# A change to a kernel

A Trainium2 kernel in raw Bass. Each change is traced through the code before it is run; then its result is given, and at the end why.

## The inputs

From the reference program:

~~~python
kernel_name = 'mk_flamingo_gated_d1_seqx_r2_8cf811'
~~~

The reference program's inputs, by name, type and shape:

~~~text
x: float32 [2, 2048, 512]
ctx_1024: float32 [2, 77, 512]
mask_BxS_ff1: float32 [2, 2048]
mask_BxS2_ik0: int32 [2, 77]
g_xattn: float32 [1]
g_ffn: float32 [1]
L0_xattn_Ws: float32 [512, 512]
L0_xattn_W: float32 [512, 512]
L0_xattn_w: float32 [512, 1]
L0_xattn_b: float32 [1, 512]
L0_xattn_Wcw: float32 [1, 512]
L0_xattn_bcw: float32 [1]
L0_xattn_Wcb: float32 [1, 512]
L0_xattn_bcb: float32 [1]
L0_ffn_clip_x: float32 [1]
L0_ffn_clip_down: float32 [1]
L0_ffn_w_gate: float32 [1408, 512]
L0_ffn_w_up: float32 [1408, 512]
L0_ffn_w_down: float32 [512, 1408]
~~~

## The kernel

This version passes the check below. Parts that the changes do not touch are left out, as marked.

~~~python
import math
import concourse.bass as bass
from concourse import mybir
from contextlib import ExitStack
def flamingo_gated_block(nc, x, ctx_in, q_mask, g_xattn, g_ffn, Ws, W, w, b, Wcw, bcw, Wcb, bcb,
                         clip_x, clip_down, w_gate, w_up, w_down, out, h_spill):
    f32 = mybir.dt.float32
    bf16 = mybir.dt.bfloat16
    i32 = mybir.dt.int32
    i16 = mybir.dt.int16
    ALU = mybir.AluOpType
    ACT = mybir.ActivationFunctionType
    AX = mybir.AxisListType.X
    B, S, D = x.shape
    T = ctx_in.shape[1]
    I = w_gate.shape[0]
    P = 128
    TILES = B * S // P
    BT = S // P
    EC = D // P
# ... lines 21 to 28 left out
    QMAX = 127.0
    MAGIC = 12582912.0
    XSLOT = 7
    STAGE = EC * T
    PIECES = 3 * STAGE
    PER_B, LAST = STAGE, 2 * STAGE
    WIDTH = (S, S - 512, 512)
# ... lines 36 to 108 stand in the diff
    GB = -(-T // JT)
    assert S == Q4 * 512 and B == 2 and D == Q4 * P and T <= 32 * KG
# ... lines 111 to 114 left out
    with stack:
        def sb(name, shape, dt=f32):
            return stack.enter_context(nc.sbuf_tensor(name, shape, dt))
        def sem(name):
            return stack.enter_context(nc.semaphore(name))
        big = sb("big", [P, SLOTS * IC * 512])
        h_slots = big[:, :].rearrange("p (s i r) -> p s i r", s=SLOTS, i=IC)
        h_int = big[:, :].bitcast(i16).rearrange("p (s i j r) -> p s i j r", s=SLOTS, i=IC, j=4)
        R0 = NSLOT * SLOT
# ... lines 124 to 130 stand in the diff
        feat = big[:, F0:Z0].rearrange("p (s c) -> p s c", s=2)
        rho_sb = big[:, Z0:Z0 + KG * 512].rearrange("p (k c) -> p k c", k=KG)
# ... lines 133 to 141 left out
        late = wd[:, :, :].rearrange("p i d -> p (i d)").bitcast(f32)
        FIT = EC * I // D
        def x_first(i):
            return early[:, i * D:(i + 1) * D] if i < FIT else late[:, (i - FIT) * D:(i - FIT + 1) * D]
        aux = sb("aux", [P, 7680])
# ... lines 147 to 149 left out
        wq_sb = aux[:, 5504:5504 + I // 2].bitcast(bf16)
        txtT = aux[:, 4096:4096 + EC * B * T].rearrange("p (k n) -> p k n", k=EC)
        wcb_bc = aux[:, 4736:4736 + 2 * EC * P].rearrange("p (c k m) -> p c k m", c=2, k=EC)
        prod_last = aux[:, 6272:6272 + 2 * Q4 * JT * GB].rearrange("p (c t n) -> p c t n", c=2, t=Q4)
        prod = aux[:, 6272:6272 + 2 * Q4 * KG * 32].rearrange("p (c t n) -> p c t n", c=2, t=Q4)
# ... lines 155 to 158 left out
        xres = [aux[:, c:c + D] for c in (3072, 2048, 2560, 0, 512, 1024, 1536)]
        x1 = aux[:, 3584:5632].rearrange("p (s c) -> p s c", s=4)
        sg = aux[:, 4608:5632].rearrange("p (s c) -> p s c", s=2)
# ... lines 162 to 167 stand in the diff
        atxt = sb("atxt", [P, EC, B * T])
        crow = sb("crow", [P, 2, B, KG * 32])
# ... lines 170 to 183 stand in the diff
        cols16 = sb("cols16", [P, 4, EC])
        wcol, bcol, cwcol = cols16[:, 0, :], cols16[:, 1, :], cols16[:, 2:4, :]
# ... lines 186 to 229 left out
        wq_ready = sem("wq_ready")
# ... lines 231 to 246 left out
        cols_ready = sem("cols_ready")
# ... lines 248 to 252 left out
        scored = sem("scored")
        y_scaled = sem("y_scaled")
        gates_ready = sem("gates_ready")
        xn_transposed = sem("xn_transposed")
# ... lines 257 to 259 left out
        max_ready = sem("max_ready")
# ... lines 261 to 263 left out
        masks_step = sem("masks_step")
        text_clamped = sem("text_clamped")
        ctab_ready = sem("ctab_ready")
        table_step = sem("table_step")
        coef_ready = sem("coef_ready")
        slide_ready = sem("slide_ready")
        e_raw = sem("e_raw")
# ... lines 271 to 277 stand in the diff
        soft_done = sem("soft_done")
        ws_ready = sem("ws_ready")
# ... lines 280 to 292 left out
        wc_spread = sem("wc_spread")
# ... lines 294 to 311 left out
        scol_ready = sem("scol_ready")
# ... lines 313 to 318 left out
        def later(at):
            return at + 3
        BEHIND = 12
        def place(p):
            u = UNIT_OF[p - LAST]
            col = (u + 1) % NSLOT * SLOT + (p - UNITS[u][0]) * 512
            return slice(col, col + 512)
        def free_at(p):
# ... lines 327 to 331 left out
            first, n = UNITS[u - NSLOT]
            return first + min(n, p + 1 - UNITS[u][0])
        def slot(a):
# ... lines 335 to 345 stand in the diff
        MAX1_AT = {at + 2: i for at, i in NORM_AT.items()}
        TRANS_AT = {at + BEHIND: i for at, i in NORM_AT.items()}
        COPY_AT = {later(at): i for at, i in TRANS_AT.items()}
        FEATS, FEAT_AT = [], {}
        for ph in range(B * EC):
            turns = {3: (-17, -9, 16, 26), 4: (10, 22, 34, 52), 5: (20, 30, 40, 50)}.get(ph, (10, 20, 30, 40))
            for part in range(Q4 if ph < EC + 2 else Q4 - 1):
# ... lines 353 to 355 left out
                FEATS.append((ph // EC, ph % EC, part, ph % 2, part * 512))
        for k in range(2):
            for i in range(EC):
# ... lines 359 to 374 stand in the diff
        WT_BYTES = [16 if kind == "d" else 32 for kind, _ in JOBS]
        RHO_AT = {PER_B + k: (0, k) for k in range(KG)}
        RHO_AT.update({LAST + 30 + 4 * k: (1, k) for k in range(KG)})
        TSCORE_AT = {PER_B + at: (0, c) for c, at in enumerate((18, 22, 50, 56))}
        TSCORE_AT.update({LAST + at: (1, c) for c, at in enumerate((46, 52, 100, 112))})
        SHIFT_AT = {PER_B + at: (0, c) for c, at in enumerate((22, 27, 54, 60))}
        SHIFT_AT.update({LAST + at: (1, c) for c, at in enumerate((84, 96, 140, 152))})
        EXP_AT = {at + BEHIND + 4: f for at, f in SHIFT_AT.items() if at < LAST}
        EXP_AFTER = {UNIT_OF[at - LAST] + 1: f for at, f in SHIFT_AT.items() if at >= LAST}
# ... lines 384 to 390 stand in the diff
            sp.dma_start(out_rows[(4 * rb + j) * P:(4 * rb + j + 1) * P, :], y[:, n % 3, :])\
              .then_inc(out_stored[n % 3], 16)
        @block.sync
        def _(sp):
            def x_pair(g):
                for i in (2 * g, 2 * g + 1):
                    sp.dma_start(x_first(i), x_rows[i * P:(i + 1) * P, :]).then_inc(x_in[g], 16)
            x_pair(0)
            x_pair(1)
            sp.dma_start(w_sb[:, :, 0:P], W.rearrange("(k p) e -> p k e", p=P)[:, :, 0:P]).then_inc(w_in[0], 16)
            sp.dma_start(ws_sb[:, :, 0:P], Ws.rearrange("(k p) e -> p k e", p=P)[:, :, 0:P]).then_inc(ws_in[0], 16)
# ... lines 402 to 408 left out
            def weight_in(job):
                kind, row = JOBS[job]
# ... lines 411 to 420 left out
            for p in range(LAST):
                if p in STATS_AT:
                    i = STATS_AT[p]
                    sp.wait_ge(stats_ready, BT + i + 1)
                    x_again(i + 4)
                if p in MAX1_AT and MAX1_AT[p] + 4 < BT:
                    i = MAX1_AT[p]
                    sp.wait_ge(max_ready, i + 1)
                    sp.wait_ge(xn_transposed, BT + i + 1)
                    x_again(i + 4)
                if p in QUANT_AT and QUANT_AT[p][1] == 3 and QUANT_AT[p][0] + 1 < NJOB:
                    sp.wait_ge(wq_ready, QUANT_AT[p][0] + 1)
                    weight_in(QUANT_AT[p][0] + 1)
            sp.wait_ge(max_ready, BT)
            sp.wait_ge(xn_transposed, TILES)
            def transpose_in(n):
                rb, j = n // 4, n % 4
                sp.wait_ge(xq_ready, n + 1)
                if n > 4:
                    sp.wait_ge(xqT_in, 16 * (n - 4))
                if rb >= 2 and j == 0:
                    sp.wait_ge(up_done, IC * (rb - 1))
                sp.dma_start_transpose(xqT[:, rb % 2, :, j * P:(j + 1) * P], xq[:, n % 2, :]).then_inc(xqT_in, 16)
            for n in range(TILES):
                if n >= 3:
                    sp.wait_ge(xu_ready, n - 2)
                sp.dma_start(xt[:, n % 3, :], x_rows[n * P:(n + 1) * P, :]).then_inc(xt_in[n % 3], 16)
# ... lines 448 to 488 left out
        def _(pool):
# ... lines 490 to 497 left out
            nc.gpsimd.memset(bcast[:, :], 1.0).then_inc(consts_one, 1)
            nc.gpsimd.memset(xslide, 0.0).then_inc(consts_one, 1)
# ... lines 500 to 505 stand in the diff
                for k in range(KG):
                    n = min(32, T - 32 * k)
# ... lines 508 to 514 left out
            def clamp_text(e):
                pool.wait_ge(atxt_ready, e + 1)
# ... lines 517 to 579 stand in the diff
            for c, src in enumerate((b, Wcw, Wcb)):
                act.dma_start(rows16[EC * (c + 1):EC * (c + 2), :], src.rearrange("o (k p) -> (o k) p", p=P))\
# ... lines 582 to 584 left out
            def copy_first(i):
                act.wait_ge(xn_transposed, i + 1)
                nc.scalar.activation(xnT[:, :, i * P:(i + 1) * P], bank(TB[i % 2]).rearrange("p (k c) -> p k c", k=EC),
                                     ACT.Identity).then_inc(xnT_ready, 1)
            def copy_feat_first(part):
# ... lines 590 to 595 stand in the diff
                cols = slice(part * 512, (part + 1) * 512)
                for t in range(t0, t1):
# ... lines 598 to 609 left out
            nc.scalar.activation(atxt[:, 0, :], bank(AB[0])[:, 0:B * T], ACT.Identity, bias=bcol[:, 0:1])\
              .then_inc(atxt_ready, 1)
# ... lines 612 to 617 stand in the diff
            early_tanh(1, 0, FIRST)
            copy_feat_first(2)
            early_tanh(2, 0, FIRST)
            held = ring[:, FIRST * S:EARLY * S].rearrange("p (t r) -> p t r", t=EARLY - FIRST)
            act.wait_ge(half_sums, EARLY - FIRST)
            nc.scalar.activation(held[:, :, 0:S // 2], held[:, :, 0:S // 2], ACT.Tanh)
            early_tanh(Q4 - 1, 0, FIRST)
            act.wait_ge(half_sums, 2 * (EARLY - FIRST))
            nc.scalar.activation(held[:, :, S // 2:S], held[:, :, S // 2:S], ACT.Tanh).then_inc(early_done, EARLY - FIRST)
            act.wait_ge(scal_in, 96)
            nc.scalar.activation(tg[:, :], scal[:, 0:2], ACT.Tanh)
            nc.scalar.activation(sig[:, :], scal[:, 2:4], ACT.Exp, scale=-1.0).then_inc(gates_ready, 1)
            def exp_scores(bt, c):
# ... lines 631 to 652 stand in the diff
                    exp_scores(*EXP_AT[p])
                if p in ACT_NO:
                    _, ph, t = PLAN[p]
                    a, bt, e = ACT_NO[p], ph // EC, ph % EC
                    if p == FIRST_ACT[ph]:
                        act.wait_ge(feat_ready, feats_for(ph))
                        act.wait_ge(atxt_ready, e + 1)
                    act.wait_ge(scored, slot_free(a))
                    nc.scalar.activation(slot(a)[:, 0:WIDTH[bt]], feat[:, ph % 2, 0:WIDTH[bt]], ACT.Tanh,
                                         bias=atxt[:, e, bt * T + t:bt * T + t + 1]).then_inc(tanh_done, 1)
            for u, (first, n) in enumerate(UNITS):
                at = (u + 1) % NSLOT * SLOT
# ... lines 665 to 678 left out
            def scale_x(n):
# ... lines 680 to 682 left out
                nc.scalar.activation(xu[:, n % 2, :], xt[:, n % 3, :], ACT.Identity, bias=beta[:, n:n + 1],
                                     scale=alpha[:, n:n + 1]).then_inc(xu_ready, 1)
# ... lines 685 to 729 left out
        def _(dve):
# ... lines 731 to 773 left out
            def row_max(buf, i):
                dve.wait_ge(xn_ready, i + 1)
                return v.tensor_reduce(mxn[:, i:i + 1], buf, AX, ALU.max, apply_absolute_value=True)
# ... lines 777 to 804 left out
            def half_sum(half):
                rows = slice(half * S // 2, (half + 1) * S // 2)
# ... lines 807 to 814 left out
            move(feat[:, 0, 3 * 512:S], bank(FB[1])).then_inc(feat_ready, 1)
            dve.wait_ge(feat_ready, 4)
            half_sum(1)
            def masks():
# ... lines 819 to 821 left out
                for part in range(Q4):
                    rows = slice(32 * part, 32 * part + T - 32 * full)
                    v.tensor_scalar(negm[rows, full:KG, :], maski[rows, full:KG, :], -NEG, NEG, ALU.mult, ALU.add)
                for j in range(JT):
# ... lines 826 to 838 stand in the diff
                home, col = LAST_FEAT[e]
                dve.wait_ge(scored, free_at(p))
                v.tensor_scalar(ring[:, place(p)], feat[:, home, col:col + 512], atxt[:, e, T + t:T + t + 1], None,
                                ALU.add).then_inc(sums_ready, 1)
# ... lines 843 to 854 stand in the diff
                    v.scalar_tensor_tensor(d, d, co[k], e, ALU.add, ALU.mult).then_inc(poly_step, 1)
                dve.wait_ge(poly_step, 4 * g + 3)
                v.tensor_scalar(d, d, co[0], None, ALU.add).then_inc(poly_step, 1)
            def x_recip(g):
                d = poly[g % 2][:, 0:WIDTH[PHASE_OF[g] // EC]]
# ... lines 860 to 875 stand in the diff
                v.tensor_copy(xnT[:, :, i * P:(i + 1) * P], bank(TB[i % 2]).rearrange("p (k c) -> p k c", k=EC))\
                 .then_inc(xnT_ready, 1)
            def copy_feat(n):
                _, _, _, home, col = FEATS[n]
                dve.wait_ge(projected, n + 1)
                move(feat[:, home, col:col + 512], bank(FB[n % 2])).then_inc(feat_ready, 1)
            def soft_rho(bt, k):
                dve.wait_ge(scored, PER_B * (bt + 1))
# ... lines 884 to 929 left out
            def quantise_weights(job, step):
                kind, row = JOBS[job]
                parts, width = (1, I) if kind == "d" else (2, 2 * D)
                lead = 4 * job
                part = width // parts
                whole = wstage[:, 0:width]
# ... lines 936 to 939 left out
                elif step == 1:
                    dve.wait_ge(wt_step, lead + 1)
                    v.tensor_scalar(wsc[:, 0:parts], wsc[:, 0:parts], 1.0 / QMAX, None, ALU.mult).then_inc(wt_step, 1)
# ... lines 943 to 949 left out
                    last.then_inc(wt_step, 1)
                else:
# ... lines 952 to 976 stand in the diff
                    text_bias(BIAS_AT[p])
                if p == later(CROW_AT):
# ... lines 979 to 981 left out
                if p == later(CROW_AT) + 1:
# ... lines 983 to 990 stand in the diff
                    stats_of(xs[:, i % 4, :], BT + i)
                if p in CHAIN_AT:
                    k = CHAIN_AT[p]
                    dve.wait_ge(stats_ready, TILES)
# ... lines 995 to 997 left out
                if p in NORM_AT:
                    i = NORM_AT[p]
                    dve.wait_ge(xs_in[i % 4], 16 * (BT // 4 + i // 4 + 1))
# ... lines 1001 to 1020 left out
                if p == MSTD_AT:
# ... lines 1022 to 1035 left out
                    v.tensor_scalar(sig[:, :], sig[:, :], 1.0, None, ALU.add).then_inc(mstd_step, 1)
                    dve.wait_ge(mstd_step, 5)
# ... lines 1038 to 1045 stand in the diff
                        if kind == "poly":
                            x_poly(g)
# ... lines 1048 to 1051 left out
                if p == LAST:
                    dve.wait_ge(feat_ready, len(FEATS))
# ... lines 1054 to 1145 left out
        def _(pe):
# ... lines 1147 to 1210 left out
            def score(p):
# ... lines 1212 to 1219 left out
                else:
                    if PLAN[p][0] == "act":
                        _, ph, t = PLAN[p]
                        bt, k, g = ph // EC, t // 32, t % 32
                        rows = wslide[:, ph % EC, 31 - g:63 - g]
# ... lines 1225 to 1227 left out
                        else:
                            pe.wait_ge(tanh_done, ACT_NO[p] + 1)
                            piece = slot(ACT_NO[p])
                    else:
# ... lines 1232 to 1239 stand in the diff
                        rows = xslide[:, n % 2, m, XPAD - 4 * j:XPAD - 4 * j + 32]
                        piece = terms[m - 1] if m else poly[n % 2]
# ... lines 1242 to 1247 left out
                last.then_inc(scored, 1)
# ... lines 1249 to 1261 left out
            def transpose_weights(job, half):
                kind, _ = JOBS[job]
# ... lines 1264 to 1277 left out
            for p in range(PIECES):
# ... lines 1279 to 1302 left out
                if p == SD_AT + BEHIND:
                    pe.wait_ge(sd_spread, 1)
                    for j in range(EC):
# ... lines 1306 to 1316 stand in the diff
                if p == UNITS[-3][0]:
                    keep_warm(30, 0)
# ... lines 1319 to 1323 left out
            nc.tensor.transpose(bank(6)[:, 0:P], bcast[:, :], ident[:, :]).then_inc(max_transposed, 1)
# ... lines 1325 to 1336 left out
            def first_rows(t):
                pe.wait_ge(xqT_ready, t + 1)
                cols = slice(t * P, (t + 1) * P)
# ... lines 1340 to 1384 left out
def kernel(**inputs):
# ... lines 1386 to 1391 left out
    for name in _INS:
        a = _np.ascontiguousarray(inputs[name])
        arrays[f"in_{name}_dram"] = a
        args.append(nc.dram_tensor(f"in_{name}_dram", a.shape, _mybir.dt.from_np(a.dtype), kind="ExternalInput").ap())
# ... lines 1396 to 1402 left out
~~~

## The check

Each version is built for the chip and then run in the instruction-level simulator with its race detector on. The run must end, and the outputs must be finite and agree with the reference within bounds. A version can fail by a data race, a semaphore race, a deadlock, NaN or inf, wrong values, a read of memory that it has not written, or a refusal by the build. The simulator fills memory that was never written with NaN and refuses most reads of bytes that still belong to an earlier tile.

## Change 1, to the kernel above

~~~diff
--- before.py
+++ after.py
@@ -36,73 +36,21 @@
     SLOT, NSLOT = 3 * S, 3
     EARLY, FIRST = 9, 6
     PHASES = B * EC
-    GROUPS = (3, 4, 4, 2, 4, 4, 4, 1)
+    GROUPS = (3, 4, 3, 4, 4, 4, 4, 3)
     LIMIT = 10.5
     NG = sum(GROUPS)
     GMAX = max(GROUPS)
     GROUP0 = [sum(GROUPS[:ph]) for ph in range(PHASES + 1)]
     T0 = 4 * GROUPS[0]
-    def make_plan():
-        step, work = (1.91, 1.49), (28.0, 21.5)
-        spread, lag, turn = (1.15, 1.08), 2.0, 6.0
-        acts, terms, exps, ops = [], [], [], []
-        clock, free = 0.0, 8.0
-        ends = []
-        for ph in range(PHASES):
-            bt = ph // EC
-            for t in range(4 * GROUPS[ph], T):
-                if len(acts) >= EARLY:
-                    clock += step[bt]
-                acts.append((bt, clock, ("act", ph, t)))
-            if ph % EC == EC - 1:
-                ends.append(clock)
-        for ph in range(PHASES):
-            bt = ph // EC
-            exps.append((free, ph))
-            free += turn
-            for j in range(GROUPS[ph]):
-                one = work[bt] * spread[bt]
-                ops.append((free, "poly", GROUP0[ph] + j))
-                ops.append((free + 0.29 * one, "recip", GROUP0[ph] + j))
-                for m in range(4):
-                    done = free + (0.76 + 0.08 * m) * one
-                    if m:
-                        ops.append((done - 0.08 * one, m, GROUP0[ph] + j))
-                    at = min(done + lag, ends[bt] - 0.01 * (4 * (GROUPS[ph] - j) - m))
-                    if bt:
-                        at = max(at, ends[0] + 0.01 * (4 * j + m + 1))
-                    terms.append((bt, at, ("term", GROUP0[ph] + j, m)))
-                free += one
-        items = sorted(acts + terms, key=lambda a: a[:2])
-        times = [at for _, at, _ in items]
-        def key(at):
-            return next((p for p, when in enumerate(times) if when >= at), len(times) - 1)
-        return [what for _, _, what in items], {key(at): ph for at, ph in exps}, [(key(at), k, g) for at, k, g in ops]
-    PLAN, EXP_E_AT, X_OPS = make_plan()
-    assert len(PLAN) == LAST and all(k[0] == "act" for k in PLAN[:EARLY]) and len(EXP_E_AT) == PHASES
-    ACT_NO, POS, FIRST_ACT, ACTS_TO = {}, {}, {}, [0] * (PHASES + 1)
-    OPENS = {}
-    for p, what in enumerate(PLAN):
-        if what[0] == "act":
-            _, ph, t = what
-            FIRST_ACT.setdefault(ph, p)
-            if p >= EARLY:
-                ACT_NO[p] = len(ACT_NO)
-            ACTS_TO[ph + 1] = len(ACT_NO)
-            OPENS.setdefault((ph // EC, t // 32), p)
-        else:
-            _, g, m = what
-            POS[g, m] = p
-            OPENS.setdefault((next(ph for ph in range(PHASES) if GROUP0[ph + 1] > g) // EC, 0), p)
-    ACT_AT = {a: p for p, a in ACT_NO.items()}
-    NACT = len(ACT_NO)
     PHASE_OF = [ph for ph in range(PHASES) for _ in range(GROUPS[ph])]
+    POOLED = [g + 1 < NG and PHASE_OF[g] // EC == PHASE_OF[g + 1] // EC for g in range(NG)]
+    POOLED_TO = [sum(POOLED[:g]) for g in range(NG + 1)]
+    TAILS_TO = [g - POOLED_TO[g] for g in range(NG + 1)]
     UNITS = []
     for n in [12] * (STAGE // 12) + [4] * 2:
         UNITS.append((LAST + sum(u[1] for u in UNITS), n))
     UNIT_OF = [u for u, (_, n) in enumerate(UNITS) for _ in range(n)]
     assert len(UNIT_OF) == STAGE
-    assert all(p < POS[g, 0 if k in ("poly", "recip") else k] for p, k, g in X_OPS)
     KG = -(-T // 32)
     Q4 = 4
     JT = 4
@@ -124,7 +72,6 @@
         ring = big[:, 0:R0]
         poly = [ring[:, k * S:(k + 1) * S] for k in (3, 4)]
         terms = [ring[:, k * S:(k + 1) * S] for k in (5, 6, 7)]
-        E = ring[:, 8 * S:9 * S]
         F0 = R0 + EC * S
         xnT = big[:, R0:F0].rearrange("p (k c) -> p k c", k=EC)
         Z0 = F0 + 2 * S
@@ -162,6 +109,9 @@
         xq = aux[:, 5632:6144].bitcast(bf16).rearrange("p (s c) -> p s c", s=2)
         y = aux[:, 5632:7168].rearrange("p (s c) -> p s c", s=3)
         scol = aux[:, 7168:7680]
+        E_HOME = [ring[:, 8 * S:9 * S], late[:, 0:S]] * 2 + [ring[:, 8 * S:9 * S], aux[:, 2048:4096]] * 2
+        coef = aux[:, 7040:7040 + PHASES * 4 * GMAX].rearrange("p (s m g) -> p s m g", s=PHASES, m=4)
+        wterm = aux[:, 7168:7168 + PHASES * 16 * GMAX].rearrange("p (s m g i) -> p s m g i", s=PHASES, m=4, g=GMAX)
         ident = sb("ident", [P, P])
         identb = sb("identb", [P, P], bf16)
         bcast = sb("bcast", [P, P])
@@ -170,14 +120,13 @@
         wslide = sb("wslide", [P, EC, 63])
         crow_last = sb("crow_last", [P, 2, JT, GB])
         ctab = sb("ctab", [P, EC, B, 4 * GMAX])
-        cpair = sb("cpair", [P, 2, GMAX, 2])
-        coef = sb("coef", [P, 2, 4, GMAX])
-        wterm = aux[:, 7040:7040 + 32 * GMAX].rearrange("p (s m g i) -> p s m g i", s=2, m=4, g=GMAX)
+        cpair = sb("cpair", [P, 2, EC, GMAX, 2])
         XPAD = 4 * GMAX - 4
         xflat = sb("xflat", [P, 8 * (XPAD + 32)])
         xslide = xflat[:, :].rearrange("p (s m c) -> p s m c", s=2, m=4)
         wneg = sb("wneg", [P, EC])
         wsum = sb("wsum", [P, EC])
+        wsum_to = sb("wsum_to", [P, PHASES])
         mask_last = sb("mask_last", [P, 1], i32)
         neg_last = sb("neg_last", [P, 1])
         rows16 = sb("rows16", [4 * EC, P])
@@ -271,7 +220,10 @@
         e_ready = sem("e_ready")
         poly_step = sem("poly_step")
         recip_ready = sem("recip_ready")
-        term_ready = sem("term_ready")
+        lead_ready = sem("lead_ready")
+        tail_ready = sem("tail_ready")
+        pooled_ready = sem("pooled_ready")
+        first_done = sem("first_done")
         tanh_done = sem("tanh_done")
         shifted = sem("shifted")
         exp_done = sem("exp_done")
@@ -335,11 +287,11 @@
             return ring[:, a % 3 * S:(a % 3 + 1) * S]
         def slot_free(a):
             return ACT_AT[a - 3] + 1 if a >= 3 else a + 1
-        MAX0_AT = {EARLY + i // 4: [j for j in range(BT) if j // 4 == i // 4] for i in range(BT)}
-        TEXT_AT = {10 + 14 * (e - 1): e for e in range(1, EC)}
+        MAX0_AT = {30 + 2 * i: i for i in range(BT)}
+        TEXT_AT = {10 + 6 * (e - 1): e for e in range(1, EC)}
         BIAS_AT = {later(at): e for at, e in TEXT_AT.items()}
-        CTAB_AT = 55
-        SPREAD_AT, CROW_AT, MASK_AT = 13, 27, 10
+        CTAB_AT = 34
+        CROW_AT, MASK_AT = 27, 10
         STATS_AT = {84 + 4 * i: i for i in range(BT)}
         CHAIN_AT = {148 + 2 * k: k for k in range(2)}
         NORM_AT = {172 + 6 * i: i for i in range(BT)}
@@ -359,16 +311,11 @@
                 FEAT_AT[(B * EC - 1) * T + 10 + 12 * k + 2 * i] = len(FEATS), i
             FEATS.append((1, 2 + k, Q4 - 1, 0, k * 512))
         LAST_FEAT = ((0, 3 * 512), (1, 3 * 512), (0, 0), (0, 512))
-        FEAT_COPY_AT = {}
-        for at, (f, k) in FEAT_AT.items():
-            if k == EC - 1:
-                ph = FEATS[f][0] * EC + FEATS[f][1] if f < len(FEATS) - 2 else PHASES
-                FEAT_COPY_AT.setdefault(max(later(at), FIRST_ACT.get(ph - 1, 0) + 2), []).append((f, ph))
         def feats_for(ph):
             return sum(bt * EC + e <= ph for bt, e, part, _, _ in FEATS[:-2])
         JOBS = [("gu", i) for i in range(IC)] + [("d", i) for i in range(EC)]
         NJOB = len(JOBS)
-        JOB_AT = (59, 75, 91, 107, 123, 179, 204, 229, 262, 276, 290, 400, 430, 460, 490)
+        JOB_AT = (50, 66, 100, 125, 268, 286, 396, 412, 428, 444, 460, 474, 488, 502, 516)
         QUANT_AT = {at + k: (job, k) for job, at in enumerate(JOB_AT) for k in range(4)}
         WT_AT = {at + 3 + BEHIND + h: (job, h) for job, at in enumerate(JOB_AT) for h in range(2)}
         WCOPY_AT = {later(at + 4 + BEHIND): job for job, at in enumerate(JOB_AT)}
@@ -384,7 +331,105 @@
         SUMS_AT = {PER_B + at: (0, c) for c, at in enumerate((46, 52, 78, 84))}
         SUMS_AT.update({LAST + at: (1, c) for c, at in enumerate((180, 204, 228, 252))})
         ROWQ = (Q4, Q4 - 1)
-        MSTD_AT, SD_AT = 520, 530
+        MSTD_AT, SD_AT, SCOL_AT = 520, 536, LAST + 4
+        EXP_E_AT = {13: 0}
+        for ph in range(1, PHASES):
+            fed = max(at for at, (n, k) in FEAT_AT.items() if n == feats_for(ph) - 1)
+            EXP_E_AT[later(fed) + 8] = ph
+        EXP_P = {ph: p for p, ph in EXP_E_AT.items()}
+        def make_plan():
+            step, exp_e, clamp = (1.91, 1.49), (1.9, 1.5), (1.25, 1.0)
+            poly, recip, prod, pooled = (8.4, 6.5), (12.9, 9.75), (2.25, 1.75), (5.7, 4.4)
+            lag, clock, free, pool_free = 2.5, 0.0, 8.0, 0.0
+            acts, terms, ops, ends, starts = [], [], [], [], []
+            for ph in range(PHASES):
+                bt = ph // EC
+                starts.append(clock)
+                clock += exp_e[bt]
+                for t in range(4 * GROUPS[ph], T):
+                    if len(acts) >= EARLY:
+                        clock += step[bt]
+                    acts.append((bt, clock, ("act", ph, t)))
+                if ph % EC == EC - 1:
+                    ends.append(clock)
+            starts.append(clock)
+            def when(p):
+                ph, skip = p // T, EARLY if p < T else 0
+                return starts[ph] + (starts[ph + 1] - starts[ph]) * (p % T - skip) / (T - skip)
+            tables = ((MAX0_AT, 0.62), (BIAS_AT, 0.35), (STATS_AT, 0.62), (NORM_AT, 0.48), (MAX1_AT, 0.62), (COPY_AT, 0.63),
+                      ({later(at): n for at, (n, k) in FEAT_AT.items() if k == EC - 1}, 0.63), (CHAIN_AT, 1.6),
+                      (QUANT_AT, 0.95), (WCOPY_AT, 0.7), (RHO_AT, 0.7), (SHIFT_AT, 1.1), (SUMS_AT, 3.4))
+            chores = sorted((when(p), cost) for table, cost in tables for p in table if EARLY <= p < LAST)
+            def run(cost):
+                nonlocal free
+                while chores and chores[0][0] <= free:
+                    free += chores.pop(0)[1]
+                at, free = free, free + cost
+                return at
+            for g in range(NG):
+                ph = PHASE_OF[g]
+                bt = ph // EC
+                first = g == GROUP0[ph]
+                if first:
+                    while chores and chores[0][0] <= when(EXP_P[ph]) + 4.0:
+                        free = max(free, chores[0][0]) + chores.pop(0)[1]
+                    free = max(free, when(EXP_P[ph]) + 4.0)
+                ops.append((run(poly[bt] + (clamp[bt] if first else 0.0)), "poly", g))
+                if bt and ends[0] - recip[bt] - 1.0 < free < ends[0] + 3.5:
+                    while chores and chores[0][0] <= ends[0] + 3.5:
+                        free = max(free, chores[0][0]) + chores.pop(0)[1]
+                    free = max(free, ends[0] + 3.5)
+                ops.append((run(recip[bt]), "recip", g))
+                if g and POOLED[g - 1]:
+                    for m in (2, 3):
+                        pool_free = max(pool_free, ops[-1][0]) + pooled[PHASE_OF[g - 1] // EC]
+                        terms.append([pool_free + lag, g - 1, m])
+                terms.append([free + lag, g, 0])
+                for m in (1,) if POOLED[g] else (1, 2, 3):
+                    ops.append((run(prod[bt]), m, g))
+                    terms.append([free + lag, g, m])
+            terms.sort(key=lambda a: (a[1], a[2]))
+            for n, (at, g, m) in enumerate(terms):
+                bt = PHASE_OF[g] // EC
+                left = 4 * (GROUP0[EC * (bt + 1)] - g) - m
+                at = min(at, ends[bt] - 0.01 * left)
+                if bt:
+                    at = max(at, ends[0] + 0.01 * (4 * (g - GROUP0[EC]) + m + 1))
+                terms[n] = (bt, at, ("term", g, m))
+            items = sorted(acts + terms, key=lambda a: a[:2])
+            times = [at for _, at, _ in items]
+            def key(at):
+                return next((p for p, late_at in enumerate(times) if late_at >= at), len(times) - 1)
+            return [what for _, _, what in items], [(key(at), k, g) for at, k, g in ops]
+        PLAN, X_OPS = make_plan()
+        assert len(PLAN) == LAST and all(k[0] == "act" for k in PLAN[:EARLY])
+        ACT_NO, POS, FIRST_ACT, ACTS_TO = {}, {}, {}, [0] * (PHASES + 1)
+        OPENS = {}
+        for p, what in enumerate(PLAN):
+            if what[0] == "act":
+                _, ph, t = what
+                FIRST_ACT.setdefault(ph, p)
+                if p >= EARLY:
+                    ACT_NO[p] = len(ACT_NO)
+                ACTS_TO[ph + 1] = len(ACT_NO)
+                OPENS.setdefault((ph // EC, t // 32), p)
+            else:
+                _, g, m = what
+                POS[g, m] = p
+                OPENS.setdefault((PHASE_OF[g] // EC, 0), p)
+        ACT_AT = {a: p for p, a in ACT_NO.items()}
+        NACT = len(ACT_NO)
+        assert all(p < POS[g, 0 if k in ("poly", "recip") else k] for p, k, g in X_OPS)
+        FEAT_COPY_AT = {}
+        for at, (f, k) in FEAT_AT.items():
+            if k == EC - 1:
+                ph = FEATS[f][0] * EC + FEATS[f][1] if f < len(FEATS) - 2 else PHASES
+                FEAT_COPY_AT.setdefault(max(later(at), FIRST_ACT.get(ph - 1, 0) + 2), []).append((f, ph))
+        def tails_done(eng, g):
+            if POOLED[g]:
+                eng.wait_ge(pooled_ready, 2 * POOLED_TO[g + 1])
+            else:
+                eng.wait_ge(tail_ready, 2 * TAILS_TO[g + 1])
         def store_out(sp, n):
             rb, j = order2[n // 4], n % 4
             sp.wait_ge(y_ready, n + 1)
@@ -500,6 +545,7 @@
             pool.wait_ge(cols_ready, 1)
             nc.gpsimd.tensor_copy(wslide[:, :, 31:32], wcol.unsqueeze(2)).then_inc(wslide_ready, 1)
             nc.gpsimd.tensor_scalar(wneg[:, :], wcol, -2.0, None, ALU.mult).then_inc(table_step, 1)
+            nc.gpsimd.tensor_copy(wcb_bc, cwcol.unsqueeze(3).to_broadcast([P, 2, EC, P])).then_inc(wc_spread, 1)
             for c, src in enumerate((g_xattn, g_ffn, clip_x, clip_down, bcw, bcb)):
                 pool.dma_start(scal[:, c:c + 1], src.partition_broadcast(P)).then_inc(scal_in, 16)
             for part in range(Q4):
@@ -517,63 +563,75 @@
                 nc.gpsimd.tensor_scalar(ctab[:, e, :, :],
                                         atxt[:, e, :].rearrange("p (b t) -> p b t", b=B)[:, :, 0:4 * GMAX],
                                         -LIMIT, LIMIT, ALU.max, ALU.min).then_inc(text_clamped, 1)
-            def tables(ph):
-                bt, e, s = ph // EC, ph % EC, ph % 2
+            def tables(bt, e0, e1):
+                n, ph0 = e1 - e0, EC * bt + e0
                 def tt(out, a, b, op):
                     nc.gpsimd.tensor_tensor(out, a, b, op).then_inc(table_step, 1)
                     steps[0] += 1
                     pool.wait_ge(table_step, steps[0])
-                pool.wait_ge(ctab_ready, 1 if e == 0 else 2)
-                if ph >= 2:
-                    pool.wait_ge(term_ready, 3 * GROUP0[ph - 1])
-                    pool.wait_ge(slide_ready, GROUP0[ph - 1])
-                c = ctab[:, e, bt, :].rearrange("p (g q i) -> p g q i", q=2, i=2)
-                w = wterm[:, s, :, :, :].rearrange("p m g (q i) -> p m g q i", q=2)
-                sm, pr, co = cpair[:, 0, :, :], cpair[:, 1, :, :], coef[:, s, :, :]
-                tt(sm, c[:, :, :, 0], c[:, :, :, 1], ALU.add)
-                tt(pr, c[:, :, :, 0], c[:, :, :, 1], ALU.mult)
-                tt(co[:, 3, :], sm[:, :, 0], sm[:, :, 1], ALU.add)
-                tt(co[:, 0, :], pr[:, :, 0], pr[:, :, 1], ALU.mult)
-                tt(co[:, 2, :], sm[:, :, 0], sm[:, :, 1], ALU.mult)
-                tt(co[:, 2, :], co[:, 2, :], pr[:, :, 0], ALU.add)
-                tt(co[:, 2, :], co[:, 2, :], pr[:, :, 1], ALU.add)
-                tt(w[:, 0, :, 0, 0], pr[:, :, 0], sm[:, :, 1], ALU.mult)
-                tt(w[:, 0, :, 1, 0], pr[:, :, 1], sm[:, :, 0], ALU.mult)
-                tt(co[:, 1, :], w[:, 0, :, 0, 0], w[:, 0, :, 1, 0], ALU.add)
+                pool.wait_ge(ctab_ready, 1 if e1 == 1 else 2)
+                ones = bcast[:, 0:n * GMAX].rearrange("p (e g) -> p e g", e=n)
+                c = ctab[:, e0:e1, bt, :].rearrange("p e (g q i) -> p e g q i", q=2, i=2)
+                w = wterm[:, ph0:ph0 + n, :, :, :].rearrange("p e m g (q i) -> p e m g q i", q=2)
+                sm, pr, co = cpair[:, 0, 0:n, :, :], cpair[:, 1, 0:n, :, :], coef[:, ph0:ph0 + n, :, :]
+                for q in range(2):
+                    tt(sm[:, :, :, q], c[:, :, :, q, 0], c[:, :, :, q, 1], ALU.add)
+                    tt(pr[:, :, :, q], c[:, :, :, q, 0], c[:, :, :, q, 1], ALU.mult)
+                tt(co[:, :, 3, :], sm[:, :, :, 0], sm[:, :, :, 1], ALU.add)
+                tt(co[:, :, 0, :], pr[:, :, :, 0], pr[:, :, :, 1], ALU.mult)
+                tt(co[:, :, 2, :], sm[:, :, :, 0], sm[:, :, :, 1], ALU.mult)
+                tt(co[:, :, 2, :], co[:, :, 2, :], pr[:, :, :, 0], ALU.add)
+                tt(co[:, :, 2, :], co[:, :, 2, :], pr[:, :, :, 1], ALU.add)
+                tt(w[:, :, 0, :, 0, 0], pr[:, :, :, 0], sm[:, :, :, 1], ALU.mult)
+                tt(w[:, :, 0, :, 1, 0], pr[:, :, :, 1], sm[:, :, :, 0], ALU.mult)
+                tt(co[:, :, 1, :], w[:, :, 0, :, 0, 0], w[:, :, 0, :, 1, 0], ALU.add)
                 for q in range(2):
                     for i in range(2):
-                        tt(w[:, 1, :, q, i], c[:, :, q, i], pr[:, :, 1 - q], ALU.mult)
-                        tt(w[:, 2, :, q, i], c[:, :, q, i], sm[:, :, 1 - q], ALU.mult)
-                        tt(w[:, 2, :, q, i], w[:, 2, :, q, i], pr[:, :, q], ALU.add)
-                        tt(w[:, 1, :, q, i], w[:, 1, :, q, i], w[:, 0, :, q, 0], ALU.add)
-                        tt(w[:, 3, :, q, i], c[:, :, q, i], bcast[:, 0:GMAX], ALU.mult)
+                        tt(w[:, :, 1, :, q, i], c[:, :, :, q, i], pr[:, :, :, 1 - q], ALU.mult)
+                        tt(w[:, :, 2, :, q, i], c[:, :, :, q, i], sm[:, :, :, 1 - q], ALU.mult)
+                        tt(w[:, :, 2, :, q, i], w[:, :, 2, :, q, i], pr[:, :, :, q], ALU.add)
+                        tt(w[:, :, 1, :, q, i], w[:, :, 1, :, q, i], w[:, :, 0, :, q, 0], ALU.add)
+                        tt(w[:, :, 3, :, q, i], c[:, :, :, q, i], ones, ALU.mult)
                 for q in range(2):
                     for i in range(2):
-                        tt(w[:, 0, :, q, i], co[:, 0, :], bcast[:, 0:GMAX], ALU.mult)
-                nc.gpsimd.tensor_scalar(wterm[:, s, :, :, :], wterm[:, s, :, :, :], wneg[:, e:e + 1], None, ALU.mult)\
-                  .then_inc(coef_ready, 1)
-            def clamp_e(ph):
-                cols = E[:, 0:WIDTH[ph // EC]]
-                pool.wait_ge(e_raw, ph + 1)
-                nc.gpsimd.tensor_scalar(cols, cols, math.exp(-2 * LIMIT), math.exp(2 * LIMIT), ALU.max, ALU.min)\
-                  .then_inc(e_ready, 1)
+                        tt(w[:, :, 0, :, q, i], co[:, :, 0, :], ones, ALU.mult)
+                for e in range(e0, e1):
+                    row = wterm[:, EC * bt + e, :, :, :]
+                    nc.gpsimd.tensor_scalar(row, row, wneg[:, e:e + 1], None, ALU.mult).then_inc(coef_ready, 1)
             def slide(g):
                 ph = PHASE_OF[g]
                 pool.wait_ge(coef_ready, ph + 1)
                 if g >= 2:
                     pool.wait_ge(scored, POS[g - 2, 3] + 1)
-                nc.gpsimd.tensor_copy(xslide[:, g % 2, :, XPAD:XPAD + 4], wterm[:, ph % 2, :, g - GROUP0[ph], :])\
+                nc.gpsimd.tensor_copy(xslide[:, g % 2, :, XPAD:XPAD + 4], wterm[:, ph, :, g - GROUP0[ph], :])\
                   .then_inc(slide_ready, 1)
+            def pooled_terms(g):
+                ph = PHASE_OF[g]
+                width = WIDTH[ph // EC]
+                e = E_HOME[ph][:, 0:width]
+                pool.wait_ge(lead_ready, g + 1)
+                if g:
+                    pool.wait_ge(scored, POS[g - 1, 3] + 1)
+                pool.wait_ge(poly_step, 4 * (g + 1) + 4)
+                nc.gpsimd.tensor_tensor(terms[1][:, 0:width], terms[0][:, 0:width], e, ALU.mult).then_inc(pooled_ready, 1)
+                pool.wait_ge(pooled_ready, 2 * POOLED_TO[g] + 1)
+                nc.gpsimd.tensor_tensor(terms[2][:, 0:width], terms[1][:, 0:width], e, ALU.mult).then_inc(pooled_ready, 1)
             clamp_text(0)
             pool.wait_ge(consts_one, 2)
-            for ph in range(PHASES):
-                tables(ph)
-                clamp_e(ph)
-                for g in range(GROUP0[ph], GROUP0[ph + 1]):
-                    slide(g)
-                if ph == 0:
-                    for e in range(1, EC):
-                        clamp_text(e)
+            tables(0, 0, 1)
+            slide(0)
+            slide(1)
+            for e in range(1, EC):
+                clamp_text(e)
+            for g in range(NG):
+                if POOLED[g]:
+                    pooled_terms(g)
+                if g == 0:
+                    tables(0, 1, EC)
+                if g == 1:
+                    tables(1, 0, EC)
+                if g + 2 < NG:
+                    slide(g + 2)
         @block.scalar
         def _(act):
             act.dma_start(rows16[0:EC, :], w.rearrange("(k p) o -> k (p o)", p=P)).then_inc(cols_in, 16)
@@ -590,6 +648,10 @@
                 act.wait_ge(projected, part + 1)
                 nc.scalar.activation(feat[:, 0, part * 512:(part + 1) * 512], bank(FB[part % 2]), ACT.Identity)\
                   .then_inc(feat_ready, 1)
+            def c_table(e0, e1):
+                act.wait_ge(text_clamped, e1)
+                nc.scalar.activation(ctab[:, e0:e1, :, :], ctab[:, e0:e1, :, :], ACT.Exp, scale=-2.0)\
+                  .then_inc(ctab_ready, 1)
             def early_tanh(part, t0, t1):
                 act.wait_ge(feat_ready, part + 1)
                 act.wait_ge(atxt_ready, 1)
@@ -612,6 +674,7 @@
             for i in range(4, 8):
                 copy_first(i)
             early_tanh(0, 0, FIRST)
+            c_table(0, 1)
             copy_feat_first(1)
             for i in range(8, 12):
                 copy_first(i)
@@ -631,22 +694,23 @@
                 act.wait_ge(shifted, Q4 * bt + c + 1)
                 es = e_sb[:, c, 0:ROWQ[bt] * KG * 32]
                 nc.scalar.activation(es, es, ACT.Exp).then_inc(exp_done, 1)
-            def c_table(e0, e1, n):
-                act.wait_ge(text_clamped, e1)
-                nc.scalar.activation(ctab[:, e0:e1, :, :], ctab[:, e0:e1, :, :], ACT.Exp, scale=-2.0)\
-                  .then_inc(ctab_ready, 1)
             def exp_e(ph):
                 width = WIDTH[ph // EC]
                 act.wait_ge(feat_ready, feats_for(ph))
-                if ph:
-                    act.wait_ge(term_ready, 3 * GROUP0[ph])
-                else:
+                if ph == 0:
                     act.wait_ge(scored, EARLY)
-                nc.scalar.activation(E[:, 0:width], feat[:, ph % 2, 0:width], ACT.Exp, scale=2.0).then_inc(e_raw, 1)
-            c_table(0, 1, 1)
+                if ph == 1:
+                    act.wait_ge(first_done, 1)
+                if ph == 5:
+                    act.wait_ge(max_ready, BT)
+                    act.wait_ge(xn_transposed, TILES)
+                if ph >= 2:
+                    tails_done(act, GROUP0[ph - 1] - 1)
+                nc.scalar.activation(E_HOME[ph][:, 0:width], feat[:, ph % 2, 0:width], ACT.Exp, scale=2.0)\
+                  .then_inc(e_raw, 1)
             for p in range(EARLY, LAST):
                 if p == CTAB_AT:
-                    c_table(1, EC, 2)
+                    c_table(1, EC)
                 if p in EXP_E_AT:
                     exp_e(EXP_E_AT[p])
                 if p in EXP_AT:
@@ -826,13 +890,26 @@
                     rows = slice(32 * j, 32 * j + len(range(j, T, JT)))
                     last = v.tensor_scalar(neg_last[rows, :], mask_last[rows, :], -NEG, NEG, ALU.mult, ALU.add)
                 last.then_inc(masks_step, 1)
-                for ph in range(PHASES):
-                    dve.wait_ge(masks_step, ph + 1)
+                n = 1
+                for ph, size in enumerate(GROUPS):
+                    same = [other for other in range(ph - ph % EC, ph) if GROUPS[other] == size]
+                    col = wsum[:, ph % EC:ph % EC + 1]
+                    if same:
+                        ins = v.tensor_tensor(wsum_to[:, ph:ph + 1], wsum_to[:, same[-1]:same[-1] + 1], col, ALU.add)
+                    else:
+                        ins = v.tensor_scalar(wsum_to[:, ph:ph + 1], col, 1.0, None, ALU.mult)
+                    ins.then_inc(masks_step, 1)
+                    n += 1
+                    dve.wait_ge(masks_step, n)
+                    if size in GROUPS[ph + 1:ph - ph % EC + EC]:
+                        continue
                     for part in range(Q4):
-                        rows = slice(32 * part, 32 * part + 4 * GROUPS[ph])
+                        rows = slice(32 * part, 32 * part + 4 * size)
                         shifted_mask = negm[rows, 0, ph // EC:ph // EC + 1]
-                        last = v.tensor_scalar(shifted_mask, shifted_mask, wsum[rows, ph % EC:ph % EC + 1], None, ALU.add)
+                        last = v.tensor_scalar(shifted_mask, shifted_mask, wsum_to[rows, ph:ph + 1], None, ALU.add)
                     last.then_inc(masks_step, 1)
+                    n += 1
+                    dve.wait_ge(masks_step, n)
             dve.wait_ge(consts_ready, 2)
             def add_text(p):
                 e, t = p // T % EC, p % T
@@ -843,12 +920,15 @@
             def x_poly(g):
                 ph = PHASE_OF[g]
                 width, j = WIDTH[ph // EC], g - GROUP0[ph]
-                e, d = E[:, 0:width], poly[g % 2][:, 0:width]
+                e, d = E_HOME[ph][:, 0:width], poly[g % 2][:, 0:width]
+                if g == GROUP0[ph]:
+                    dve.wait_ge(e_raw, ph + 1)
+                    v.tensor_scalar(e, e, math.exp(-2 * LIMIT), math.exp(2 * LIMIT), ALU.max, ALU.min).then_inc(e_ready, 1)
                 dve.wait_ge(e_ready, ph + 1)
                 dve.wait_ge(coef_ready, ph + 1)
                 if g >= 2:
                     dve.wait_ge(scored, POS[g - 2, 0] + 1)
-                co = [coef[:, ph % 2, m, j:j + 1] for m in range(4)]
+                co = [coef[:, ph, m, j:j + 1] for m in range(4)]
                 v.scalar_tensor_tensor(d, e, co[3], e, ALU.add, ALU.mult).then_inc(poly_step, 1)
                 for k in (2, 1):
                     dve.wait_ge(poly_step, 4 * g + 3 - k)
@@ -860,16 +940,23 @@
                 dve.wait_ge(poly_step, 4 * g + 4)
                 v.reciprocal(d, d).then_inc(recip_ready, 1)
             def x_term(g, m):
-                width = WIDTH[PHASE_OF[g] // EC]
+                ph = PHASE_OF[g]
+                width = WIDTH[ph // EC]
+                e = E_HOME[ph][:, 0:width]
+                if g:
+                    dve.wait_ge(scored, POS[g - 1, m] + 1)
                 if m == 1:
                     dve.wait_ge(recip_ready, g + 1)
-                    src = poly[g % 2]
+                    if g:
+                        tails_done(dve, g - 1)
+                    v.tensor_tensor(terms[0][:, 0:width], poly[g % 2][:, 0:width], e, ALU.mult).then_inc(lead_ready, 1)
                 else:
-                    dve.wait_ge(term_ready, 3 * g + m - 1)
-                    src = terms[m - 2]
-                if g:
-                    dve.wait_ge(scored, POS[g - 1, m] + 1)
-                v.tensor_tensor(terms[m - 1][:, 0:width], src[:, 0:width], E[:, 0:width], ALU.mult).then_inc(term_ready, 1)
+                    if m == 2:
+                        dve.wait_ge(lead_ready, g + 1)
+                    else:
+                        dve.wait_ge(tail_ready, 2 * TAILS_TO[g] + 1)
+                    v.tensor_tensor(terms[m - 1][:, 0:width], terms[m - 2][:, 0:width], e, ALU.mult)\
+                     .then_inc(tail_ready, 1)
             def copy_xnT(i):
                 dve.wait_ge(xn_transposed, BT + i + 1)
                 dve.wait_ge(projected, Q4 * EC)
@@ -952,25 +1039,23 @@
                     dve.wait_ge(wt_step, lead + 4)
                     if job:
                         dve.wait_ge(wq_transposed, job)
-                    v.tensor_scalar(wq_sb[:, 0:width], whole, MAGIC, QMAX, ALU.subtract, ALU.min).then_inc(wq_ready, 1)
                     if kind == "d":
                         move(sd[:, row:row + 1], wsc[:, 0:1])
                     else:
                         move(sgu[:, row, :], wsc[:, 0:2])
+                    v.tensor_scalar(wq_sb[:, 0:width], whole, MAGIC, QMAX, ALU.subtract, ALU.min).then_inc(wq_ready, 1)
             def copy_weights(job):
                 kind, row = JOBS[job]
                 cols = slice(row * P, (row + 1) * P)
                 dve.wait_ge(wq_transposed, job + 1)
                 if kind == "d":
+                    tails_done(dve, GROUP0[EC] - 1)
                     move(wd[:, 0:8, cols], bankb(WB[0]).rearrange("p (j c) -> p j c", j=8))
                     move(wd[:, 8:IC, cols], bankb(WB[1])[:, 0:(IC - 8) * P]
                          .rearrange("p (j c) -> p j c", j=IC - 8)).then_inc(wq_copied, 1)
                 else:
                     move(wgu8[:, :, cols], bankb(WB[0]).rearrange("p (j c) -> p j c", j=2 * EC)).then_inc(wq_copied, 1)
             for p in range(EARLY, PIECES):
-                if p == SPREAD_AT:
-                    dve.wait_ge(cols_ready, 1)
-                    v.tensor_copy(wcb_bc, cwcol.unsqueeze(3).to_broadcast([P, 2, EC, P])).then_inc(wc_spread, 1)
                 if p == MASK_AT:
                     masks()
                 if p in BIAS_AT:
@@ -983,8 +1068,10 @@
                     dve.wait_ge(crow_ready, 1)
                     v.tensor_copy(crow_last[:, :, :, :], crow[:, :, 1, 0:JT * GB].rearrange("p n (g j) -> p n j g", j=JT))
                 if p in MAX0_AT:
-                    for i in MAX0_AT[p]:
-                        row_max(x_first(i), i)
+                    i = MAX0_AT[p]
+                    last = row_max(x_first(i), i)
+                    if i == BT - 1:
+                        last.then_inc(first_done, 1)
                 if p in STATS_AT:
                     i = STATS_AT[p]
                     dve.wait_ge(xs_in[i % 4], 16 * (i // 4 + 1))
@@ -1038,8 +1125,9 @@
                     v.reciprocal(sig[:, :], sig[:, :])
                 if p == SD_AT:
                     v.tensor_copy(sd_bc, sd[:, :].unsqueeze(2).to_broadcast([P, EC, P])).then_inc(sd_spread, 1)
-                if p == later(SD_AT + BEHIND):
+                if p == SCOL_AT:
                     dve.wait_ge(sd_transposed, 1)
+                    dve.wait_ge(slide_ready, NG)
                     v.tensor_copy(scol, bank(TB[0])).then_inc(scol_ready, 1)
                 for at, kind, g in X_OPS:
                     if at == p:
@@ -1232,8 +1320,12 @@
                         _, n, m = PLAN[p]
                         ph = PHASE_OF[n]
                         bt, k, j = ph // EC, 0, n - GROUP0[ph]
-                        if m:
-                            pe.wait_ge(term_ready, 3 * n + m)
+                        if m == 1:
+                            pe.wait_ge(lead_ready, n + 1)
+                        elif m and POOLED[n]:
+                            pe.wait_ge(pooled_ready, 2 * POOLED_TO[n] + m - 1)
+                        elif m:
+                            pe.wait_ge(tail_ready, 2 * TAILS_TO[n] + m - 1)
                         else:
                             pe.wait_ge(recip_ready, n + 1)
                             pe.wait_ge(slide_ready, n + 1)
@@ -1306,11 +1398,12 @@
                         last = nc.tensor.transpose(bank(TB[0])[:, j * P:(j + 1) * P], sd_bc[:, j, :], ident[:, :])
                     last.then_inc(sd_transposed, 1)
                 if p == LAST:
-                    pe.wait_ge(scol_ready, 1)
                     pe.wait_ge(wq_copied, NJOB)
                 if p in TSCORE_AT:
                     bt, c = TSCORE_AT[p]
                     if c == 0:
+                        if bt:
+                            pe.wait_ge(scol_ready, 1)
                         pe.wait_ge(rho_copied, KG * (bt + 1))
                         pe.wait_ge(feat_ready, len(FEATS) if bt else feats_for(EC))
                     transpose_scores(bt, c)
~~~

### Trace

1. Hunks in order.
- GROUPS becomes (3,4,3,4,4,4,4,3); POOLED, POOLED_TO and TAILS_TO are new.
- `E` gives way to `E_HOME`: ring 8S:9S, `late[:, 0:S]` and `aux[:, 2048:4096]`. `coef` and `wterm` move in aux, `cpair` grows, `wsum_to` is new.
- `term_ready` splits into `lead_ready`, `tail_ready` and `pooled_ready`; `first_done` is new.
- MAX0, TEXT, CTAB, JOB, SD, SCOL and EXP_E positions change; `make_plan` is rewritten.
- Pool: builds `wcb_bc`, batched `tables`, `pooled_terms`; no E clamp.
- Activation: early `c_table`, new waits in `exp_e`.
- Vector: `wsum_to` masks, E clamp, split `x_term`, moved `wq_ready`, wait before wd copies, `first_done`, later `scol`.
- PE: new term waits, and `scol_ready` moves from LAST to the second batch's first TSCORE.

2. Sizes. STAGE must be 12n+8 with STAGE = 4T. T = 77 fits: STAGE 308, LAST 616, KG 3. JOB_AT has 15 entries, so IC = 11, and D = 512, EC = 4. S = Q4*512 = 2048, so TILES = 32.

3. Does aux hold the new tables? `coef` is 8*4*4 = 128 columns, 7040..7168. `wterm` is 8*16*4 = 512, 7168..7680, the exact end. `prod` ends at 6272+768 = 7040. `scol` shares `wterm`'s columns, and its write follows `dve.wait_ge(slide_ready, NG)`, after the last slide read. `y` reaches 7168 only in the output stage. SBUF growth outside aux is about a hundred bytes per partition.

4. Masks. Batch 0 sizes are 3,4,3,4. ph0 and ph1 only write `wsum_to` (masks_step 2, 3). ph2 adds column 2 to ph0's sum and applies to 12 rows; ph3 adds to ph1's and applies to 16 rows. Batch 1: ph4 and ph5 accumulate, ph6 applies, ph7 applies alone. Each wait equals the increments so far, and the sums match the old per-phase adds.

5. Tables. coef_ready reaches 1, then 4, then 8. Every `tt` waits for its own step, so reuse of `cpair` is ordered. Operands are `[P, n, G]` in SBUF, legal on Pool. `ctab_ready` 2 comes at p = 34, after BIAS_AT 13, 19, 25 and the text clamps, which precede `pooled_terms(0)` in Pool order.

6. Can Pool deadlock? pooled_terms(0) wants lead_ready 1 and poly_step 8, that is poly(1), still phase 0 with coef_ready 1. pooled_terms(2) wants poly(3), which needs coef_ready 2 (made at g=0) and e_raw 2 from exp_e(1). exp_e(1) wants `first_done`, set at p = 60, and that row_max needs nothing from phase 1. exp_e(2) wants pooled_ready 6, after exp_e(1) in order. g=13 is unpooled: Vector's lead waits pooled_ready 26, then tail_ready gets to 2. slide(15) waits POS[13,3], which Vector can finish. No cycle is visible.

7. Term buffers. lead(g) overwrites `terms[0]` after `tails_done(dve, g - 1)` and POS[g-1,1]. Pool overwrites `terms[1]`, `terms[2]` after POS[g-1,3]+1. PE waits 2*POOLED_TO+1 and +2, or the tail equivalents. These counts are exact.

8. E in `late`. IC*D/2 = 2816 columns hold 2048. x_first tiles 11..15 live there until row_max 15; exp_e(1) waits `first_done`, and Vector is FIFO. exp_e(3) waits phase 1's tails. The d-weight copies write wd from p = 493 and wait tail_ready 2, which follows every phase 3 reader. Ordered.

9. E in `aux[:, 2048:4096]`, phases 5 and 7. Who else has those bytes? `exp_e(5)` adds `act.wait_ge(max_ready, BT)` and `act.wait_ge(xn_transposed, TILES)`: the waits that retire the four-slot `xs` buffer, 4*512 = 2048 columns. The definitions of `xs` and `xt` are left out, but these waits fit `xs` at 2048:4096.

10. The sync queue ends its p loop with exactly the same two waits, `sp.wait_ge(max_ready, BT)` and `sp.wait_ge(xn_transposed, TILES)`. It then issues `sp.dma_start(xt[:, n % 3, :], ...)` with no wait for n < 3. Such waits make sense when `xt` reuses the bytes of `xs`. `xres` begins at 3072, 2048, 2560. With `xt` at 2048:3584 the slots retire for n = 29, 30, 31 as slots 2, 0, 1, which is columns 3072, 2048, 2560: the same order. That is an inference from printed lines, not a printed address.

11. When does that DMA run? The last wait in the loop is wq_ready 14, for job 13, at JOB_AT 502+3 = 505. Then `xt` tiles 0, 1 and 2 load at once. The phase 7 exponential is issued near 6*77+57 = 519 and is read by Vector and Pool until the last terms below LAST = 616. The hunk adds nothing to the sync queue: no `tails_done`, no scored wait. If the addresses are as step 10 derives, DMA writes and exp/multiply accesses to aux 2048:3584 are unordered. Neither old E nor old terms lay in aux, so the old waits sufficed there.

12. Does some other wait close it? `xu_ready` gates only n >= 3. wq_ready 14 comes from Vector in the middle of batch 1 and orders nothing after p = 505. `weight_in` is partly left out, but it cannot wait for phase 7's tails before issuing job 14, whose quantising starts at 516.

13. Others. `wcb_bc` on Pool now starts earlier, at aux 4736..5760; any prior tenants are left out. PE's use of TB[0] between SD and TSCORE is also partly hidden; the moved `scol_ready` wait precedes the score transposes. WB jobs stay clear of TRANS_AT 184..274 and of TSCORE 326..364 much as before.

14. Weighing. The new pipeline's semaphores count out correctly. The weak place is phase 5/7's E in aux 2048:4096 against the early `xt` prefetch, whose guards retire only `xs`. The forecast is an unordered DMA write against E, a data race; the doubt is the unprinted address of `xt`.

Verdict before the run: it fails with a data race (chance of passing: 36 in 100).

### Result

The version failed with a data race.

~~~text
RaceCondition: Single-core race (core 0)
WRITE(aux) without proper synchronization with prior op WRITE(aux) which is Activation instruction #471, but this WRITE is only synchronized with Activation instructions through #466. The current op is SDMA packets on HWDGE queue of SP (qSPDynamicHW) engines 0,1,2,3,4,5,6,7,8,9,10,11,12,13,14,15 (#78 on engine 0).
Prior Instruction I-1967 : ACT Activation wait:S[pooled_ready]>=42 out=[dt.float32@aux_set+2048:[[7680, 128], [1, 1536]]] in=[dt.float32@big_set+28672:[[33792, 128], [1, 1536]], 0, 2, 0] func=ActivationFunctionType.Exp  update:S[e_raw]++1
Current Instruction I-188 :  SP DMACopy wait:S[xn_transposed]>=32 out=[dt.float32@aux_set+2048:[[7680, 128], [1, 512]]] in=[dt.float32@in_x_dram_set:[[512, 128], [1, 512]]] queue=qSPDynamicHW mode=Copy oob_is_err=True cce_op=AluOpType.bypass single_packet=False ant_dge_precooked=True  update:S[xt_in0]+=16
~~~

## Trying a fix

Steps 10 to 12 found it: I-188 is the unguarded `xt` load at aux 2048. I-1967, waiting for `pooled_ready` 42, is `exp_e(7)`, whose 1536 columns it overwrites. The sync queue must wait for the final tails of phase 7 before its first `xt` load.

~~~diff
--- before.py
+++ after.py
@@ -479,4 +479,5 @@
             sp.wait_ge(max_ready, BT)
             sp.wait_ge(xn_transposed, TILES)
+            tails_done(sp, NG - 1)
             def transpose_in(n):
                 rb, j = n // 4, n % 4
~~~

Group 28 is unpooled, so the new wait is `tail_ready` 4. Its last increment follows Vector's reads, and Vector's lead of group 28 has already waited for `pooled_ready` 54, covering Pool. The exponential precedes both through `e_raw`. Job 14's load is issued earlier, so a cycle is unlikely. The remaining risk is a fault after p = 505 that the early stop hid, in left-out output-stage lines. Chance of passing: 77 in 100.

The patched version passed the check.

The run confirms that the added wait orders the first `xt` loads after phase 7's E; the patched version was not run on a chip. It cures the fault and gives up the overlap of these loads with phase 7. "whose 1536 columns it overwrites" is false of I-188: it writes 512 of them; slots 0, 1 and 2 together cover 1536 if they lie one after another in `aux`, as step 10 infers; the message prints slot 0 alone.

## Why change 1 failed

The deciding rule comes from the code and the message: each later writer of reused bytes on another engine or queue must be ordered, here by a wait of its own or through a chain of waits, after the earlier writer and its readers. A wait that retires only an older tenant does not do that.

Before the change E was `ring[:, 8 * S:9 * S]`, outside aux, so the sync queue's waits sufficed. The Trainium skill's architecture page calls unsynchronised concurrent access to the same memory a real hazard, so a chip could lose E or x data (not run).

The trace in hindsight. The forecast before the run was right, and by the right cause; steps 10 and 11 decided it. The printed address aux+2048 with `xt_in0` settles step 10's inferred home for `xt` slot 0; the home of `xs` in step 9 stays inferred. Step 11's "near 6*77+57 = 519" is unsound: 57 needs turn 40, but `range(Q4 if ph < EC + 2 else Q4 - 1)` gives phase 7 only three parts, with turns 10, 20 and 30. With the same offsets that gives about 509, still after 505; the exact position rests on left-out lines. T = 77 in step 2 need not be guessed: the inputs give `ctx_1024` as float32 [2, 77, 512], and `T = ctx_in.shape[1]`. Step 13's "much as before" is false for TRANS_AT: the old JOB_AT entries 179, 204 and 229 put weight transposes at 194 to 195, 219 to 220 and 244 to 245, inside 184..274, whereas the new entries leave that range free. These counts hold on recount: 29 groups, 27 pooled, 2 unpooled, 32 tiles. The deadlock question of step 6 is settled for the simulator by the patched version, which ran to its end.

To carry over. When a buffer moves into a shared region, list every later tenant on every queue, prefetch DMAs included, and check that each is ordered, by its own wait or through a chain, after the new buffer's last writer and last readers, not only after the previous tenant's.
